# A change to a kernel

A Trainium2 kernel in raw Bass. Each change is traced through the code before it is run; then its result is given, and at the end why.

## The inputs

From the reference program:

~~~python
kernel_name = 'mk_adaln_ffn_d2_seqx_r4_9d0da3'
~~~

The reference program's inputs, by name, type and shape:

~~~text
x: float32 [64, 64, 1024]
cond_128: float32 [64, 128]
fside_S_0: float32 [64]
L0_cond_W0: float32 [128, 128]
L0_cond_b0: float32 [128]
L0_cond_W1: float32 [128, 128]
L0_cond_b1: float32 [128]
L0_cond_W2: float32 [128, 8]
L0_cond_b2: float32 [8]
L0_cond_weight: float32 [8, 64, 64, 1]
L0_cond_bias_k: float32 [8, 64]
L0_ffn_weight: float32 [1024, 1024]
L0_ffn_lora_A: float32 [8, 1024, 16]
L0_ffn_lora_B: float32 [8, 16, 1024]
L0_ffn_gw1: float32 [32, 1024]
L0_ffn_gb1: float32 [32]
L0_ffn_ln_gamma: float32 [32]
L0_ffn_ln_beta: float32 [32]
L0_ffn_gw2: float32 [8, 32]
L0_ffn_gb2: float32 [8]
L1_cond_weight: float32 [64, 16, 9]
L1_cond_c_weight: float32 [64, 128]
L1_ffn_W: float32 [1024, 1024]
L1_ffn_b: float32 [1024]
L1_ffn_Wq: float32 [256, 1024]
L1_ffn_Wk: float32 [256, 1024]
L1_ffn_A: float32 [8, 16, 1024]
L1_ffn_Bm: float32 [8, 1024, 16]
~~~

## The kernel

This version passes the check below. Parts that the changes do not touch are left out, as marked.

~~~python
from contextlib import ExitStack
import numpy as np
import concourse.bass as bass
from concourse import mybir
P = 128
B, C, D = 64, 64, 1024
J = D // P
TILES = B * C // P
E, R = 8, 16
ER = E * R
HG = 32
GRP, GC = 4, 16
TAPS, PAD = 9, 4
KATT, HID, EMB = 8, 128, 128
CAPACITY = int(3.0 * B * C / E)
ALPHA0 = 1.0 / R
LN_EPS = 1e-05
DK = 32
SCALE1 = float(1.0 / np.sqrt(DK))
OUT0 = HG + ER + D
COLS0 = [384, 416, 384]
START0 = [0, 384, 800, OUT0]
BANK0, WIDE0 = COLS0[0], COLS0[1]
QK = E * DK
BANKS1 = [(0, 320), (320, 640), (640, 1152), (1152, 1664)]
OUT1 = 1664
ROW = ER + D
TMP0, Y0 = HG, HG + ER
END = HG + ROW
AHEAD, XB = 3, 4
SPLIT = BANK0 - HG
S = J
W = P + 1
WS = 3 * P // 2
BG = 2 * GRP
ALU = mybir.AluOpType
ACT = mybir.ActivationFunctionType
# ... lines 38 to 40 left out
X = mybir.AxisListType.X
def program(nc, a, out):
    with ExitStack() as ctx:
        def sb(name, shape, dt=F32):
            return ctx.enter_context(nc.sbuf_tensor(name, shape, dt))
        def psum(name, shape):
            return ctx.enter_context(nc.psum_tensor(name, shape, F32))
        def sem(name):
            return ctx.enter_context(nc.semaphore(name))
        def pair(name):
            return [sem(f"{name}0"), sem(f"{name}1")]
        spill = nc.dram_tensor("spill", (B * C, ROW), F32, kind="Internal").ap()
        cond_rows = nc.dram_tensor("cond_rows", (B, C), F32, kind="Internal").ap()
        x1_round = nc.dram_tensor("x1_round", (2, 2, P, D // 2), F32, kind="Internal").ap()
        def f32(ap):
            return ap.bitcast(F32)
        def positions(u, h):
            return x1_round[u, h].rearrange("(b c) (s i) -> (c s) b i", c=GC, i=P)
        weights = sb("weights", [P, J * OUT1 * 2], F32R)
        w0 = [weights[:, J * 2 * START0[k]:J * 2 * START0[k + 1]].rearrange("p (j s n) -> p j s n", j=J, s=2)
              for k in range(3)]
        w1 = weights[:, :].rearrange("p (j s n) -> p j s n", j=J, s=2)
# ... lines 63 to 65 left out
        yh, yl = (part[:, s, :].rearrange("p (k n) -> p k n", k=3) for s in range(2))
        X0 = J * 2 * OUT0
        wide = weights[:, X0 - 512:X0]
        xs = weights[:, X0:X0 + 4 * D].rearrange("p (b s j t) -> p b s j t", b=2, s=2, j=J)
# ... lines 70 to 74 left out
        xo = sb("xo", [P, 2, D])
        row = sb("row", [P, 2, OUT0])
        row_last = xo[:, 1, 0:OUT0 - BANK0]
        staging = sb("staging", [P, 2 * OUT1 + E * (HG + 1)])
        stage = staging[:, 0:2 * OUT1].rearrange("p (u n) -> p u n", u=2)
# ... lines 80 to 93 left out
        ones = sb("ones", [P, P], F32R)
        wsum = sb("wsum", [P, OUT0])
        biased = sb("biased", [P, OUT0])
        aggc = sb("aggc", [P, TILES])
        b1bc = wsum[:, 0:D]
# ... lines 99 to 123 left out
        tmp01 = mixf[:, 0:2 * ER].rearrange("p (t e) -> p t e", t=2)
        y01 = (whole[:, :, :].rearrange("p j t -> p (j t)"), biased[:, 0:D])
        hw = mixf[:, 320:448].rearrange("p (e r) -> p e r", e=E)
        hw_hl = sb("hw_hl", [P, 2 * P], F32R)
# ... lines 128 to 132 left out
        def set_halves(part_of, h, w):
            n = part_of * 6 + h * 3 + w
            return [sets[n][:, 0:P], sets[n][:, P:2 * P]] if n < len(sets) else last_set
# ... lines 136 to 143 left out
        def by_batch(t):
            return isinstance(t, int) and t < 2
        def run_of(t, part_of, b, g):
            g0, flat = [r for r in runs01[t][part_of, b] if r[0] <= g][-1]
            return flat[:, (g - g0) * WS:(g - g0 + 1) * WS]
        def stationary(t, part_of, h, g, w):
            if by_batch(t):
                return run_of(t, part_of, h, g)[:, 64 * w:64 * w + P]
            return set_halves(part_of, h, w)[g]
        def z_blocks(w):
            return z[:, :, :].rearrange("p (b g) w -> p b g w", b=2)[:, :, :, w:w + P - 1:2]
        def tokens_of(t, tokens, h):
            if by_batch(t):
                return tokens[:, :, 64 * h:64 * h + 64]
            return tokens[:, :, :].rearrange("p j (b t) -> p j b t", b=2)[:, :, :, 32 * h:32 * h + 32]
        ps = psum("ps", [P, 8, 512])
        BY0, BM0, BC = (4, 5, 7), (1, 2, 3), (0, 6)
        BM_END = (4, 6)
# ... lines 162 to 169 left out
        CPACK = 754
# ... lines 171 to 183 left out
        last_in = sem("last_in")
# ... lines 185 to 188 left out
        biased0, biased12 = sem("biased0"), sem("biased12")
        row_ready0, row_ready12 = sem("row_ready0"), sem("row_ready12")
        mix_terms, mix_ready = sem("mix_terms"), sem("mix_ready")
        def banks(name):
            return [sem(f"{name}_{k}") for k in range(3)]
# ... lines 194 to 216 left out
        def half_x(t, h):
            return xo[:, t, 512 * h:512 * h + 512].rearrange("p (j t) -> p j t", j=4)
        def later(t, n):
            return not isinstance(t, int) or t >= n
        def tiles(eng, body, head=2, tail=2):
            for t in range(head):
                body(t, t % 2, t // 2)
            with eng.Fori(head // 2, (TILES - tail) // 2) as it:
                for u in range(2):
                    body(it * 2 + u, u, it)
            for t in range(TILES - tail, TILES):
                body(t, t % 2, t // 2)
        def periods(eng, body):
            for t in range(8):
                body(t, t % XB, t // 2)
            with eng.Fori(2, 6) as it:
                for b in range(XB):
                    body(it * XB + b, b, it * 2 + b // 2)
            for t in range(24, TILES - AHEAD):
                body(t, t % XB, t // 2)
        def item(t, k):
            return (k - 1) * AHEAD + t - (TILES - AHEAD)
        def is_end(t, k):
            return isinstance(t, int) and t >= TILES - AHEAD and k > 0
        CATCH_UP = 24
        def routed(t):
            return t + 2 if isinstance(t, int) and t > CATCH_UP else t + 1
        def y_slot(t, k):
            if isinstance(t, int) and k == 0 and t in (1, 2):
                return t
            return (1, 2)[item(t, k) % 2] if is_end(t, k) else k
        def slot_before(t, k):
            if isinstance(t, int) and t < 3 and k == 0:
                return None
            if at(t, 0):
                return 0, k
            if is_end(t, k):
                i = item(t, k)
                return (i + 1, TILES - AHEAD - 1) if i < 2 else (1 + (i - 2) // AHEAD, TILES - AHEAD + (i - 2) % AHEAD)
            return k, t - 1
        def mix_bank(t, k):
            if k == 0 and isinstance(t, int) and t in (1, 2):
                return BC[2 - t]
            return BM_END[item(t, k) % 2] if is_end(t, k) else BM0[k]
        def row_part(t, u, k):
            lo, hi = START0[k], START0[k + 1]
            return row_last[:, lo - BANK0:hi - BANK0] if at(t, TILES - 1) and k > 0 else row[:, u, lo:hi]
        def tw_bank(t):
            if isinstance(t, int) and t < 2:
                return BP1[t]
            return BQ[2] if at(t, 2) else BQ[1]
        def x1_row(t, u):
            return y01[t] if isinstance(t, int) and t < 2 else row[:, u, Y0:END]
        def at(t, n):
            return isinstance(t, int) and t == n
        def before_end(t, n):
            return not isinstance(t, int) or t + n < TILES
# ... lines 274 to 281 left out
        NCH = len(chunks)
        by_pool = (N_LB0, N_CONV, N_LB1, N1, N1 + 4)
        buffers = [stage[:, k // 4, k % 4 * BANK0:k % 4 * BANK0 + BANK0] for k in range(J)] + \
                  [stage[:, k, 0:4 * WIDE0] for k in range(2)] + \
                  [xo[:, :, :].rearrange("p u d -> p (u d)")[:, 0:4 * WIDE0], stage[:, 0, :], stage[:, 1, :]]
        THIRD = N1 + 1
# ... lines 288 to 290 left out
        before = [{8: [0, 1, 2, 3], 9: [4, 5, 6, 7], 11: [8], N0: [9, 11], N0 + 1: [11]}.get(n) or
                  [m for m in range(n) if where[m] == where[n]][-1:] for n in range(NCH)]
        aside = {4: N_LB0, 5: N_CONV, 6: N_LB1, 7: N1}
        def low_of(n):
            mine = [len(parts_of(m)) for m in range(n + 1) if (m in by_pool) == (n in by_pool)]
            return (stage_lo_pool if n in by_pool else stage_lo), sum(mine)
        def highs(n):
            return sum(len(parts_of(m)) for m in range(n + 1))
        def parts_of(n):
            src, hi, lo = chunks[n]
            if n != THIRD:
                return [(src, staged(n), hi, lo)]
            ends = [0, D, D + C * KATT, OUT1]
            free = [xo[:, 0, :], consts[:, 0:C * KATT], attc[:, :, :].rearrange("p t k -> p (t k)")]
            return [(src[:, a0:a1], to[:, 0:a1 - a0], hi[:, a0:a1], lo[:, a0:a1])
                    for a0, a1, to in zip(ends, ends[1:], free)]
        def staged(n):
            shape = chunks[n][1].shape[1:]
            size = int(np.prod(shape))
            flat = buffers[where[n]][:, 0:size]
            if len(shape) == 1:
                return flat
            return flat.rearrange("p (k n) -> p k n", k=shape[0]) if len(shape) == 2 else \
                flat.rearrange("p (m g n) -> p m g n", m=shape[0], g=shape[1])
        block = ctx.enter_context(nc.Block())
        @block.sync
        def _(sp):
            def chunk(n):
                for m in before[n]:
                    sp.wait_ge(*low_of(m))
                for src, to, _, _ in parts_of(n):
                    sp.dma_start(to, src).then_inc(stage_in[where[n]], 16)
            def load_xt(t, u):
                sp.dma_start(xo[:, u, :], a["xt"][bass.ts(t, P), :]).then_inc(xt_in[u], 16)
            def load_xr0(t, u):
                sp.dma_start(row[:, u, 0:BANK0], a["xr"][bass.ts(t, P), 0:BANK0]).then_inc(xr0_in[u], 16)
            def load_xr12(t, u):
                dst = row_last[:, :] if at(t, TILES - 1) else row[:, u, BANK0:OUT0]
                landed = last_in if at(t, TILES - 1) else xr12_in[u]
                sp.dma_start(dst, a["xr"][bass.ts(t, P), BANK0:OUT0]).then_inc(landed, 16)
            def spill0(t, u):
                sp.dma_start(spill[bass.ts(t, P), 0:SPLIT], row[:, u, HG:BANK0]).then_inc(spilled0[u], 16)
            def spill12(t, u):
                src = row_last[:, :] if at(t, TILES - 1) else row[:, u, BANK0:OUT0]
                sp.dma_start(spill[bass.ts(t, P), SPLIT:ROW], src).then_inc(spilled12[u], 16)
            def load_bias(t, u):
                src = cond_rows.rearrange("b o -> (b o)")[bass.ts(t, P)]
                sp.dma_start(bias_in[:, u, :], src.unsqueeze(0).to_broadcast([P, P])).then_inc(bias_ld[u], 16)
# ... lines 339 to 356 left out
            sp.wait_ge(cond_dve, 6)
            sp.dma_start(cond_rows, ctxo).then_inc(cond_out, 16)
            sp.wait_ge(*low_of(10))
            load_xt(3, 1)
            load_xt(4, 0)
            sp.wait_ge(x_lo, 4)
            load_xt(5, 1)
            sp.wait_ge(cond_out, 16)
            load_bias(0, 0)
            load_bias(1, 1)
            for u in range(2):
                sp.wait_ge(mix_read[0], u + 1)
                spill0(u, u)
            sp.wait_ge(spilled0[0], 16)
            sp.wait_ge(counted, 1)
            load_xr0(2, 0)
            def counts(*values):
                return [v if isinstance(v, int) else sp.snap(v) for v in values]
            def x1_store(t, u):
                ready = counts(t * 2 + 1, t * 2 + 2)
                src = x1_row(t, u)
                if later(t, 2):
                    loaded_before, = counts(t * 32 - 32)
                    sp.wait_ge(z_in, loaded_before)
                    sp.sem_inc(passed_sp, 1)
                for h in range(2):
                    sp.wait_ge(x1_ready, ready[h])
                    q = slice(512 * h, 512 * h + 512)
                    sp.dma_start(x1_round[u, h], src[:, q]).then_inc(x1_out[h], 16)
            def z_load(t, u):
                out_done, split_before = counts(t * 16 + 16, t * 24)
                if at(t, 0):
                    sp.wait_ge(blank, 1)
                if later(t, 1):
                    sp.wait_ge(z_hi, split_before)
                    sp.wait_ge(z_lo, split_before)
                    sp.sem_inc(passed_sp, 1)
                for h in range(2):
                    sp.wait_ge(x1_out[h], out_done)
                    sp.sem_inc(passed_sp, 1)
                    w = 1 - h
                    sp.dma_start(z[64 * h:64 * h + 64, :, w:w + P], positions(u, h)).then_inc(z_in, 16)
            def phase_a(t, b, it):
                u = b % 2
                now, routed, ahead, more = counts(t, t + 2, t + AHEAD, t + 5)
                if later(t, 1):
                    sp.wait_ge(mix_read[2], now)
                    sp.sem_inc(passed_sp, 1)
                    spill12(t - 1, 1 - u)
                    left, = counts((it + u) * 16)
                    sp.wait_ge(spilled12[1 - u], left)
                    sp.sem_inc(passed_sp, 1)
                load_xr12(t + 1, 1 - u)
                sp.wait_ge(mix_read[0], ahead)
                sp.sem_inc(passed_sp, 1)
                spill0(t + 2, u)
                left, = counts((it + u + 1) * 16)
                sp.wait_ge(spilled0[1 - u], left)
                sp.sem_inc(passed_sp, 1)
                sp.wait_ge(counted, routed)
                sp.sem_inc(passed_sp, 1)
                load_xr0(t + AHEAD, 1 - u)
                if before_end(t, 6):
                    sp.wait_ge(x_lo, more)
                    sp.sem_inc(passed_sp, 1)
                    load_xt(t + 6, u)
                if isinstance(t, int) and t + 1 in aside:
                    chunk(aside[t + 1])
            def load_row(t, u):
                sp.dma_start(row[:, u, HG:END], spill[bass.ts(t, P), :]).then_inc(row_in[u], 16)
            periods(sp, phase_a)
            first_end = TILES - AHEAD
            sp.wait_ge(x_lo, TILES)
            load_xr12(TILES - 1, 1)
            sp.wait_ge(mix_ready, TILES * 2)
            for k in range(2):
                sp.dma_start(tmp01[:, k, :], spill[k * P:k * P + P, 0:ER]).then_inc(tmp_in, 16)
            sp.dma_start(y01[0], spill[0:P, ER:ROW]).then_inc(row_in[0], 16)
            chunk(N1 + 1)
            chunk(N1 + 2)
            chunk(N1 + 3)
            sp.wait_ge(mix_read[2], first_end)
            spill12(first_end - 1, 0)
            sp.wait_ge(spilled12[0], (first_end + 1) // 2 * 16)
            load_xr12(TILES - 2, 0)
            sp.wait_ge(mix_read[0], TILES)
            spill0(TILES - 1, 1)
            sp.wait_ge(biased12, TILES)
            sp.dma_start(b1bc, a["b1"].to_broadcast([P, D])).then_inc(b1_in, 16)
            x1_store(0, 0)
            sp.wait_ge(row_ready12, TILES)
            sp.dma_start(y01[1], spill[P:2 * P, ER:ROW]).then_inc(row_in[1], 16)
            z_load(0, 0)
            chunk(N1 + 4)
            x1_store(1, 1)
            chunk(N1 + 5)
            z_load(1, 1)
            sp.wait_ge(mix_read[2], TILES - 2)
            spill12(TILES - 3, 1)
            sp.wait_ge(mix_read[2], TILES - 1)
            spill12(TILES - 2, 0)
            chunk(N1 + 6)
            sp.wait_ge(spilled12[0], TILES // 2 * 16)
            sp.wait_ge(spilled0[0], TILES // 2 * 16)
            load_row(2, 0)
            sp.wait_ge(mix_read[2], TILES)
            spill12(TILES - 1, 1)
            chunk(N1 + 7)
            sp.wait_ge(spilled12[1], TILES // 2 * 16)
            sp.wait_ge(spilled0[1], TILES // 2 * 16)
            def next_row(t, u):
                added, left = counts(t * 2 - 2, t * 16 - 16)
                sp.wait_ge(xb_ready, added)
                for h in range(2):
                    sp.wait_ge(x1_out[h], left)
                    sp.sem_inc(passed_sp, 1)
                load_row(t, u)
            def next_bias(t, u):
                read_before, = counts(t * 8 - 8)
                sp.wait_ge(conv_read, read_before)
                sp.sem_inc(passed_sp, 1)
                load_bias(t, u)
            def phase_b(t, u, it):
                if before_end(t, 2):
                    next_bias(t + 2, u)
                    x1_store(t + 2, u)
                if before_end(t, 3):
                    next_row(t + 3, 1 - u)
                if before_end(t, 2):
                    z_load(t + 2, u)
                if at(t, TILES - 1):
                    for h in range(2):
                        sp.wait_ge(y_read, t * 2 + h + 1)
                        q = slice(512 * h, 512 * h + 512)
                        sp.dma_start(out[bass.ts(t, P), q], xo[:, u, q]).then_inc(last_stored[h], 16)
                    return
                twice, = counts(t * 2 + 2)
                sp.wait_ge(y_read, twice)
                sp.sem_inc(passed_sp, 1)
                sp.dma_start(out[bass.ts(t, P), :], xo[:, u, :]).then_inc(stored[u], 16)
            tiles(sp, phase_b, tail=4)
            for u in range(2):
                sp.wait_ge(stored[u], (TILES // 2 - u) * 16)
                sp.wait_ge(last_stored[u], 16)
        @block.gpsimd
        def _(pool):
            pool.memset(f32(ones[:, :]), 1.0).then_inc(zeroed, 1)
            pool.memset(eps[:, :], LN_EPS).then_inc(zeroed, 1)
            pool.memset(f32(mix_hl[:, :, :, :]), 0.0).then_inc(zeroed, 1)
            pool.memset(count[:, :], 0.0).then_inc(zeroed, 1)
            def mix_product(t):
                if later(t, 1):
                    pool.wait_ge(mix_ready, t * 2)
                    pool.sem_inc(passed_pool, 1)
                coef = attc[:, bass.ds(t, 1), :].to_broadcast([P, C, KATT])
                pool.tensor_tensor(mixw[:, :, :], attw[:, :, :], coef, ALU.mult).then_inc(mix_terms, 1)
            def row_init0(t, u, it):
                pool.wait_ge(biased0, t + 1)
                pool.wait_ge(xr0_in[u], it * 16 + 16)
                dst = row[:, u, 0:BANK0]
                pool.tensor_tensor(dst, dst, biased[:, 0:BANK0], ALU.add).then_inc(row_ready0, 1)
            def row_init12(t, u, it):
                pool.wait_ge(biased12, t + 1)
                if at(t, TILES - 1):
                    pool.wait_ge(last_in, 16)
                else:
                    pool.wait_ge(xr12_in[u], it * 16 + 16)
                dst = row_last[:, :] if at(t, TILES - 1) else row[:, u, BANK0:OUT0]
                pool.tensor_tensor(dst, dst, biased[:, BANK0:OUT0], ALU.add).then_inc(row_ready12, 1)
            def split_lo(n):
                pool.wait_ge(stage_hi, highs(n))
                _, hi, lo = chunks[n]
                pool.tensor_tensor(lo, staged(n), f32(hi), ALU.subtract).then_inc(stage_lo_pool, 1)
            pool.wait_ge(consts_in, 16)
            pool.wait_ge(attc_ready, 1)
            row_init0(0, 0, 0)
            row_init0(1, 1, 0)
            row_init12(0, 0, 0)
            row_init0(2, 0, 1)
            def phase_a(t, b, it):
                u = b % 2
                if before_end(t, 4):
                    mix_product(t + 4)
                row_init12(t + 1, 1 - u, it + u)
                if before_end(t, 3):
                    row_init0(t + 3, 1 - u, it + 1 + u)
                if isinstance(t, int) and t in aside:
                    split_lo(aside[t])
                if at(t, 2):
                    pool.memset(z[:, :, :], 0.0).then_inc(blank, 1)
            pool.wait_ge(cond_out, 16)
            periods(pool, phase_a)
            pool.wait_ge(tmpw_ready, 1)
            row_init12(TILES - 2, 0, TILES // 2 - 1)
            row_init12(TILES - 1, 1, TILES // 2 - 1)
            pool.wait_ge(b1_in, 16)
            def phase_b(t, u, it):
                if at(t, 0):
                    pool.wait_ge(*low_of(THIRD))
                if at(t, 1):
                    split_lo(N1 + 4)
                    pool.wait_ge(z_lo, 48)
                    pool.wait_ge(spilled12[1], TILES // 2 * 16)
                pool.wait_ge(x1_ready, t * 2 + 2)
                if later(t, 2):
                    pool.wait_ge(stored[u], it * 16)
                src = x1_row(t, u)
                natural = xo[:, u, :].rearrange("p (i j) -> p j i", j=J)
                for h in range(2):
                    q = slice(512 * h, 512 * h + 512)
                    pool.tensor_tensor(natural[:, PAD * (1 - h):PAD * (1 - h) + J // 2, :],
                                       src[:, q].rearrange("p (s i) -> p s i", i=P),
                                       b1bc[:, q].rearrange("p (s i) -> p s i", i=P), ALU.add).then_inc(xb_ready, 1)
            tiles(pool, phase_b, tail=4)
        @block.scalar
        def _(act):
            def split_hi(n):
                act.wait_ge(stage_in[where[n]], 16 * turn[n] * len(parts_of(n)))
                if n == N1 + 1:
                    act.wait_ge(main_done[0], TILES)
                if n in (N1 + 2, N1 + 3):
                    act.wait_ge(main_done[1], TILES)
                if n == N1 + 4:
                    act.wait_ge(main_done[2], TILES - 2)
                if n > N1 + 4:
                    act.wait_ge(main_done[2], TILES)
                if n == N1 + 5:
                    act.wait_ge(conv_done, 2)
                for _, whole_part, hi, _ in parts_of(n):
                    act.activation(hi, whole_part, ACT.Copy).then_inc(stage_hi, 1)
            def x_high(t, b, it):
                act.wait_ge(xt_in[b % 2], it * 16 + 16)
                if later(t, XB):
                    act.wait_ge(main_done[2], t - AHEAD)
                act.activation(x_hl[b][0], xo[:, b % 2, :].rearrange("p (j t) -> p j t", j=J),
                               ACT.Copy).then_inc(x_hi, 1)
            def y_high(t, k):
                act.wait_ge(main_done[k], t + 1)
                previous = slot_before(t, k)
                if previous is not None:
                    act.wait_ge(mix_done[previous[0]], previous[1] + 1)
                slot = y_slot(t, k)
                act.activation(yh[:, slot, 0:COLS0[k]], ps[:, BY0[slot], 0:COLS0[k]], ACT.Copy).then_inc(y_hi[k], 1)
            def bias0_of(t):
                if later(t, 1):
                    act.wait_ge(row_ready0, t)
                    act.sem_inc(passed_act, 1)
                act.activation(biased[:, 0:BANK0], wsum[:, 0:BANK0], ACT.Copy,
                               scale=aggc[:, bass.ds(t, 1)]).then_inc(biased0, 1)
            def bias12_of(t):
                if later(t, 1):
                    act.wait_ge(row_ready12, t)
                    act.sem_inc(passed_act, 1)
                act.activation(biased[:, BANK0:OUT0], wsum[:, BANK0:OUT0], ACT.Copy,
                               scale=aggc[:, bass.ds(t, 1)]).then_inc(biased12, 1)
            def column_sums(k):
                act.wait_ge(wsum_done, k + 1)
                act.activation(wsum[:, START0[k]:START0[k + 1]], ps[:, BM0[k], 0:COLS0[k]],
                               ACT.Copy).then_inc(wsum_ready, 1)
            def root(t):
                act.wait_ge(var_ready, t + 1)
                act.activation(sc[:, 0:1], mv[:, 1:2], ACT.Sqrt, bias=eps[:, 0:1]).then_inc(std_ready, 1)
            act.wait_ge(zeroed, 2)
            act.activation(sc[:, 7:8], eps[:, :], ACT.Gelu).then_inc(tables, 1)
            act.wait_ge(warmed, 3)
            act.dma_start(xo[:, 0, 512:D], a["xt"][0:P, 512:D]).then_inc(xt_in[0], 16)
            act.wait_ge(first_in, 16)
            act.activation(x_hl[0][0][:, 0:4, :], half_x(0, 0), ACT.Copy).then_inc(first_hi, 1)
            for n in range(4):
                split_hi(n)
            act.wait_ge(xt_in[0], 16)
            act.activation(x_hl[0][0][:, 4:8, :], half_x(0, 1), ACT.Copy).then_inc(x_hi, 1)
            for n in range(4, 8):
                split_hi(n)
            act.wait_ge(cond_in, 16)
            act.wait_ge(cond_pe, 1)
            act.activation(h1, ps[:, BC[0], 0:B], ACT.Gelu, bias=cb0).then_inc(cond_act, 1)
            act.wait_ge(second_in, 16)
            act.activation(x_hl[1][0][:, 0:4, :], half_x(1, 0), ACT.Copy).then_inc(first_hi, 1)
            act.wait_ge(cond_pe, 2)
            act.activation(h2, ps[:, BC[1], 0:B], ACT.Gelu, bias=cb1).then_inc(cond_act, 1)
            act.wait_ge(xt_in[1], 16)
            act.activation(x_hl[1][0][:, 4:8, :], half_x(1, 1), ACT.Copy).then_inc(x_hi, 1)
            act.activation(sc[:, 6:7], eps[:, :], ACT.Exp).then_inc(tables, 1)
            act.wait_ge(cond_dve, 2)
            act.activation(ex, lg, ACT.Exp, bias=am[:, 0:1]).then_inc(cond_act, 1)
            y_high(0, 0)
            x_high(2, 2, 1)
            column_sums(0)
            split_hi(8)
            split_hi(9)
            y_high(1, 0)
            act.wait_ge(cond_pe, 7)
            for h in range(2):
                q = slice(64 * h, 64 * h + 64)
                pick = ps[q, BC[1], 192:192 + B].rearrange("p (t two) -> p two t", two=2)[:, h, :]
                act.activation(aggc[q, :], pick, ACT.Copy).then_inc(aggc_ready, 1)
            act.wait_ge(wsum_ready, 1)
            act.wait_ge(aggc_ready, 2)
            bias0_of(0)
            split_hi(10)
            y_high(2, 0)
            split_hi(11)
            bias0_of(1)
            column_sums(1)
            x_high(3, 3, 1)
            bias0_of(2)
            y_high(0, 1)
            root(0)
            column_sums(2)
            act.wait_ge(wsum_ready, 3)
            bias12_of(0)
            def phase_a(t, b, it):
                if later(t, 2):
                    y_high(t + 2, 0)
                if at(t, 0):
                    y_high(0, 2)
                bias12_of(t + 1)
                if later(t, 1):
                    y_high(t, 1)
                    root(routed(t))
                    y_high(t, 2)
                if before_end(t, XB):
                    x_high(t + XB, b, it + 2)
                if at(t, 0):
                    y_high(3, 0)
                    root(1)
                if before_end(t, AHEAD):
                    bias0_of(t + AHEAD)
                if isinstance(t, int) and t in aside:
                    split_hi(aside[t])
                if at(t, CATCH_UP):
                    root(t + 2)
            periods(act, phase_a)
            def tw_high(t):
                act.wait_ge(tw_t, t + 1)
                if later(t, 1):
                    act.wait_ge(lora0, t * 2)
                act.activation(tw_h, ps[:, tw_bank(t), 0:P], ACT.Copy).then_inc(tw_hi, 1)
            def z_high(t):
                if at(t, 0):
                    act.wait_ge(main_done[1], TILES)
# ... lines 699 to 714 left out
            def conv_high(t, u):
                for h in range(2):
                    act.wait_ge(conv_read, t * 8 + h * 4 + 4)
                    if h == 0 and later(t, 2):
                        act.wait_ge(y_done, t * 2 - 2)
                    act.activation(tokens_of(t, lhs_h[:, u], h), tokens_of(t, whole, h), ACT.Copy).then_inc(cv_hi, 1)
            def q_copy(t):
                act.wait_ge(q_done, t + 1)
                if later(t, 1):
                    act.wait_ge(hw_ready, t * 2)
                act.activation(qs, ps[:, BQ[0], 0:320], ACT.Copy).then_inc(q_copied, 1)
            def soft_exp(t):
                act.wait_ge(sm_max, t + 1)
                act.activation(e8[:, :], s8[:, :], ACT.Exp, bias=sc[:, 5:6], scale=SCALE1).then_inc(sm_exp, 1)
            def hw_high(t):
                act.wait_ge(hw_t, t + 1)
                if later(t, 1):
                    act.wait_ge(y_done, t * 2)
                act.activation(hw_h, ps[:, BQ[0], 384:512], ACT.Copy).then_inc(hw_hi, 1)
            y_high(TILES - 1, 0)
            bias12_of(TILES - 2)
            root(TILES - 1)
            act.activation(sc[:, 6:7], eps[:, :], ACT.Exp).then_inc(tables, 1)
            y_high(TILES - 3, 1)
            act.wait_ge(counted, TILES)
            act.activation(gex[:, :], dv_all[:, :], ACT.Exp).then_inc(gexp, 1)
            split_hi(N1 + 1)
            y_high(TILES - 2, 1)
            tw_high(0)
            bias12_of(TILES - 1)
            y_high(TILES - 1, 1)
            split_hi(N1 + 2)
            tw_high(1)
            split_hi(N1 + 3)
            y_high(TILES - 3, 2)
            z_high(0)
            y_high(TILES - 2, 2)
            split_hi(N1 + 4)
            conv_high(0, 0)
            y_high(TILES - 1, 2)
            split_hi(N1 + 5)
            z_high(1)
            def phase_b(t, u, it):
                if at(t, 0):
                    split_hi(N1 + 6)
                if before_end(t, 2):
                    tw_high(t + 2)
                if at(t, 0):
                    split_hi(N1 + 7)
                q_copy(t)
                soft_exp(t)
                if before_end(t, 1):
                    conv_high(t + 1, 1 - u)
                hw_high(t)
                if before_end(t, 2):
                    z_high(t + 2)
            tiles(act, phase_b, tail=4)
        @block.vector
        def _(dve):
            links = {"base": 0, "n": 0}
            def restart(base):
                links["base"], links["n"] = base, 0
            def link(ins, alone=False):
                links["n"] += 1
                ins.then_inc(link_s, 1)
                dve.wait_ge(link_s, links["base"] + links["n"])
                if alone:
                    dve.sem_inc(passed_dve, 1)
            def split_lo(n, first=0, count=3):
                dve.wait_ge(stage_hi, highs(n))
                for _, whole_part, hi, lo in parts_of(n)[first:first + count]:
                    dve.tensor_tensor(lo, whole_part, f32(hi), ALU.subtract).then_inc(stage_lo, 1)
            def mix_matrix(t, b):
                if later(t, XB):
                    dve.wait_ge(mix_terms, t - AHEAD)
                    dve.wait_ge(mix_done[2], t - AHEAD)
                else:
                    coef = attc[:, t:t + 1, :].to_broadcast([P, C, KATT])
                    link(dve.tensor_tensor(mixw[:, :, :], attw[:, :, :], coef, ALU.mult))
                link(dve.tensor_reduce(mixs[:, :], mixw[:, :, :], X, ALU.add))
                for h in range(2):
                    q = slice(64 * h, 64 * h + 64)
                    link(dve.tensor_copy(mix_hl[q, b, 0, q], mixs[q, :]))
                for h in range(2):
                    q = slice(64 * h, 64 * h + 64)
                    dve.tensor_tensor(mix_hl[q, b, 1, q], mixs[q, :], f32(mix_hl[q, b, 0, q]),
                                      ALU.subtract).then_inc(mix_ready, 1)
            def x_low(t, b):
                dve.wait_ge(x_hi, t + 1)
                hi, lo = x_hl[b]
                dve.tensor_tensor(lo, xo[:, b % 2, :].rearrange("p (j t) -> p j t", j=J), f32(hi),
                                  ALU.subtract).then_inc(x_lo, 1)
            def y_low(t, k):
                dve.wait_ge(y_hi[k], t + 1)
                slot, n = y_slot(t, k), COLS0[k]
                dve.tensor_tensor(yl[:, slot, 0:n], ps[:, BY0[slot], 0:n], f32(yh[:, slot, 0:n]),
                                  ALU.subtract).then_inc(y_lo[k], 1)
            def evict(t, u, k):
                dve.wait_ge(mix_done[k], t + 1)
                dve.wait_ge(row_ready0 if k == 0 else row_ready12, t + 1)
                dst = row_part(t, u, k)
                dve.tensor_tensor(dst, ps[:, mix_bank(t, k), 0:dst.shape[1]], dst, ALU.add).then_inc(mix_read[k], 1)
            def route(t, u, between=None):
                hg = row[:, u, 0:HG]
                oh = oh_all[:, t, :] if isinstance(t, int) else oh_all[:, bass.ds(t, 1), :].rearrange("p a e -> p (a e)")
                dv = dv_all[:, t:t + 1] if isinstance(t, int) else dv_all[:, bass.ds(t, 1)]
                dve.wait_ge(mix_read[0], t + 1)
                link(dve.bn_stats(stats[:, :], hg), alone=True)
                dve.bn_aggr(mv[:, :], stats[:, :]).then_inc(var_ready, 1)
                dve.wait_ge(std_ready, t + 1)
                link(dve.reciprocal(sc[:, 1:2], sc[:, 0:1]))
                link(dve.scalar_tensor_tensor(hg, hg, mv[:, 0:1], gam, ALU.subtract, ALU.mult))
                link(dve.scalar_tensor_tensor(hg, hg, sc[:, 1:2], bet, ALU.mult, ALU.add))
                link(dve.scalar_tensor_tensor(gated[:, :, 0:HG], hg[:, None, :].to_broadcast([P, E, HG]), 0.0, gw2,
                                              ALU.max, ALU.mult))
                link(dve.tensor_reduce(gate[:, :], gated[:, :, :], X, ALU.add), alone=True)
                if between is not None:
                    y_low(*between)
                link(dve.max(top[:, :], gate[:, :]), alone=True)
                link(dve.max_index(idx[:, :], top[:, :], gate[:, :]))
                link(dve.tensor_copy(idf[:, :], idx[:, 0:2]))
                link(dve.tensor_tensor(oh.rearrange("p (k e) -> p k e", k=2), iota[:, None, :].to_broadcast([P, 2, E]),
                                       idf[:, :, None].to_broadcast([P, 2, E]), ALU.is_equal))
                link(dve.tensor_tensor(dv, top[:, 1:2], top[:, 0:1], ALU.subtract))
                dve.tensor_tensor(count[:, :], count[:, :], oh, ALU.add).then_inc(counted, 1)
                dve.wait_ge(counted, t + 1)
            MIX_LINKS, ROUTE_LINKS = 3, 11
            A_LINKS = MIX_LINKS + ROUTE_LINKS
            dve.memset(f32(wide), 1.0).then_inc(wide_set, 1)
            dve.wait_ge(first_hi, 1)
            dve.tensor_tensor(x_hl[0][1][:, 0:4, :], half_x(0, 0), f32(x_hl[0][0][:, 0:4, :]),
                              ALU.subtract).then_inc(first_lo, 1)
            for n in range(4):
                split_lo(n)
            dve.wait_ge(x_hi, 1)
            dve.tensor_tensor(x_hl[0][1][:, 4:8, :], half_x(0, 1), f32(x_hl[0][0][:, 4:8, :]),
                              ALU.subtract).then_inc(x_lo, 1)
            for n in range(4, 8):
                split_lo(n)
            dve.wait_ge(first_hi, 2)
            dve.tensor_tensor(x_hl[1][1][:, 0:4, :], half_x(1, 0), f32(x_hl[1][0][:, 0:4, :]),
                              ALU.subtract).then_inc(first_lo, 1)
            dve.wait_ge(cond_pe, 3)
            dve.tensor_tensor(lg, ps[0:B, BC[0], 64:64 + KATT], cb2, ALU.add).then_inc(cond_dve, 1)
            dve.wait_ge(cond_dve, 1)
            dve.tensor_reduce(am[:, 0:1], lg, X, ALU.max, negate=True).then_inc(cond_dve, 1)
            dve.wait_ge(x_hi, 2)
            dve.tensor_tensor(x_hl[1][1][:, 4:8, :], half_x(1, 1), f32(x_hl[1][0][:, 4:8, :]),
                              ALU.subtract).then_inc(x_lo, 1)
            dve.wait_ge(cond_act, 3)
            restart(0)
            link(dve.tensor_reduce(am[:, 1:2], ex, X, ALU.add))
            link(dve.reciprocal(am[:, 2:3], am[:, 1:2]))
            dve.tensor_scalar(att, ex, am[:, 2:3], None, ALU.mult).then_inc(cond_dve, 1)
            dve.wait_ge(cond_dve, 3)
            dve.tensor_tensor(att_m, att[:, None, :].to_broadcast([B, TILES, KATT]),
                              batch_tile[:, :, None].to_broadcast([B, TILES, KATT]), ALU.mult).then_inc(cond_dve, 1)
            x_low(2, 2)
            dve.wait_ge(cond_pe, 5)
            dve.tensor_copy(attT, ps[0:KATT, BC[1], 64:64 + B]).then_inc(cond_dve, 1)
            dve.tensor_tensor(ctxo, ps[0:B, BC[1], 128:128 + C], fs_bc, ALU.add).then_inc(cond_dve, 1)
            dve.wait_ge(cond_pe, 6)
            dve.tensor_copy(attc[:, :, :].rearrange("p t k -> p (t k)"),
                            ps[:, BC[0], 128:128 + TILES * KATT]).then_inc(attc_ready, 1)
            dve.wait_ge(zeroed, 4)
            dve.wait_ge(consts_in, 16)
            dve.wait_ge(attc_ready, 1)
            restart(2)
            mix_matrix(0, 0)
            split_lo(8)
            split_lo(9)
            y_low(0, 0)
            y_low(1, 0)
            split_lo(10)
            mix_matrix(1, 1)
            split_lo(11)
            y_low(2, 0)
            mix_matrix(2, 2)
            evict(0, 0, 0)
            evict(1, 1, 0)
            x_low(3, 3)
            y_low(0, 1)
            dve.wait_ge(gates_in, 16)
            link(dve.tensor_copy(gated[:, :, HG:HG + 1], gb2[:, :, None]))
            route(0, 0)
            A_BASE = 2 + AHEAD * (MIX_LINKS + 1) + 1 + ROUTE_LINKS
            assert links["n"] == A_BASE - 2, links["n"]
            def links_before(t):
                caught_up = isinstance(t, int) and t > CATCH_UP
                return A_BASE + t * A_LINKS + (1 if later(t, 1) else 0) + (ROUTE_LINKS if caught_up else 0)
# ... lines 905 to 947 left out
            def x1_add(t, u):
                base = x1_row(t, u)
                if isinstance(t, int) and t < 2:
                    dve.wait_ge(row_in[t], 16)
                for h in range(2):
                    dve.wait_ge(lora0, t * 2 + h + 1)
                    q = slice(512 * h, 512 * h + 512)
                    dve.tensor_tensor(base[:, q], ps[:, BP0[h], :], base[:, q], ALU.add).then_inc(x1_ready, 1)
            def gates(t, u, it):
                first = isinstance(t, int) and t < 2
                src = tmp01[:, t, :] if first else row[:, u, TMP0:TMP0 + ER]
                wexp = oh_all[:, bass.ds(t, 1), 0:E].rearrange("p a e -> p (a e)")
                if first:
                    dve.wait_ge(tmp_in, 32)
                else:
                    dve.wait_ge(row_in[u], it * 16 + 16)
                if later(t, 1):
                    dve.wait_ge(tw_t, t)
                dve.tensor_tensor(tmpw[:, :, :], src.rearrange("p (e r) -> p e r", e=E),
                                  wexp[:, :, None].to_broadcast([P, E, R]), ALU.mult).then_inc(tmpw_ready, 1)
            def tw_low(t):
                dve.wait_ge(tw_hi, t + 1)
                dve.tensor_tensor(tw_l, ps[:, tw_bank(t), 0:P], f32(tw_h), ALU.subtract).then_inc(tw_lo, 1)
# ... lines 971 to 999 left out
            def conv_read_low(t, u, it):
# ... lines 1001 to 1004 left out
                for h in range(2):
# ... lines 1006 to 1012 left out
                    if by_batch(t):
                        parts = ps[:, pair0:pair0 + 2, :].rearrange("p k (g s n) -> p (k g) s n", g=2, s=2)
                        part0, part1 = (parts[:, :, s].rearrange("p g (r o) -> p g r o", r=J) for s in range(2))
                        dst = whole[:, :, 64 * h:64 * h + 64].rearrange("p r (g o) -> p g r o", g=GRP)
                        add = bias_in[:, u, 64 * h:64 * h + 64].rearrange("p (g o) -> p g o", g=GRP)
                        dve.tensor_tensor(dst, part0, add[:, :, None, :].to_broadcast([P, GRP, J, GC]),
                                          ALU.add).then_inc(conv_part, 4)
                        dve.wait_ge(conv_part, t * 8 + h * 4 + 4)
                        dve.tensor_tensor(dst, part1, dst, ALU.add).then_inc(conv_read, 4)
                        if at(t, 0) and h == 0:
                            evict(T2, 0, 2)
                        continue
                    parts = ps[:, pair0:pair0 + 2, :].rearrange("p g (k s r o) -> p g k s r o", k=2, s=2, r=J)
                    where_to = whole[:, :, :].rearrange("p r (b g o) -> p b g r o", b=2, g=GRP)[:, :, 2 * h:2 * h + 2]
                    add = bias_in[:, u, :].rearrange("p (b g o) -> p b g o", b=2, g=GRP)[:, :, 2 * h:2 * h + 2]
                    for b in range(2):
                        for k in range(2):
                            q, to = slice(64 * b, 64 * b + 64), slice(64 * k, 64 * k + 64)
                            dve.tensor_tensor(where_to[to, b], parts[q, :, k, 0],
                                              add[to, b, :, None, :].to_broadcast([64, 2, J, GC]),
                                              ALU.add).then_inc(conv_part, 1)
                    dve.wait_ge(conv_part, t * 8 + h * 4 + 4)
                    for b in range(2):
                        for k in range(2):
                            q, to = slice(64 * b, 64 * b + 64), slice(64 * k, 64 * k + 64)
                            dve.tensor_tensor(where_to[to, b], parts[q, :, k, 1], where_to[to, b],
                                              ALU.add).then_inc(conv_read, 1)
                for h in range(2):
                    dve.wait_ge(cv_hi, t * 2 + h + 1)
# ... lines 1042 to 1048 left out
            dve.wait_ge(gexp, 1)
            link(dve.tensor_scalar(gg[:, :, 1], gex[:, :], 1.0, None, ALU.add))
            link(dve.reciprocal(gg[:, :, 0], gg[:, :, 1]))
            link(dve.tensor_tensor(gg[:, :, 1], gex[:, :], gg[:, :, 0], ALU.mult))
# ... lines 1053 to 1056 left out
            link(dve.tensor_tensor(oh_all[:, :, :], oh_all[:, :, :],
                                   allow[:, None, :].to_broadcast([P, TILES, 2 * E]), ALU.mult))
            link(dve.tensor_tensor(oh_all[:, :, 0:E], oh_all[:, :, 0:E], oh_all[:, :, E:2 * E], ALU.add))
            B_BASE = links_before(TILES - AHEAD) + links["n"]
            gates(0, 0, 0)
# ... lines 1062 to 1084 left out
            S_LINKS = 6
            def experts(t):
# ... lines 1087 to 1089 left out
                link(dve.tensor_tensor(prod[:, :, :], ps[:, BQ[1], 0:QK].rearrange("p (e d) -> p e d", e=E),
                                       qs[:, 0:QK].rearrange("p (e d) -> p e d", e=E), ALU.mult))
                link(dve.tensor_reduce(s8[:, :], prod[:, :, :], X, ALU.add))
                link(dve.tensor_reduce(sc[:, 6:7], s8[:, :], X, ALU.max))
                dve.tensor_scalar(sc[:, 5:6], sc[:, 6:7], -SCALE1, None, ALU.mult).then_inc(sm_max, 1)
                dve.wait_ge(sm_exp, t + 1)
                link(dve.tensor_reduce(sc[:, 6:7], e8[:, :], X, ALU.add))
                link(dve.reciprocal(sc[:, 6:7], sc[:, 6:7]))
                link(dve.tensor_scalar(w8[:, :], e8[:, :], sc[:, 6:7], None, ALU.mult))
# ... lines 1099 to 1106 left out
            def hw_low(t):
                dve.wait_ge(hw_hi, t + 1)
                dve.tensor_tensor(hw_l, ps[:, BQ[0], 384:512], f32(hw_h), ALU.subtract).then_inc(hw_lo, 1)
            def y_out(t, u):
                for h in range(2):
                    dve.wait_ge(y_done, t * 2 + h + 1)
                    if h == 0:
                        dve.wait_ge(xb_ready, t * 2 + 2)
                    o = xo[:, u, 512 * h:512 * h + 512]
                    dve.tensor_tensor(o, ps[:, BQ[2 + h], :], o, ALU.add).then_inc(y_read, 1)
            def phase_b(t, u, it):
                if at(t, 0):
# ... lines 1119 to 1138 left out
        def _(pe):
            def split_product(out_ap, lhs, rhs, first=True, last=True):
                pe.matmul(out_ap, lhs[0], rhs[0], start=first, stop=False, skip_group_check=True)
                pe.matmul(out_ap, lhs[0], rhs[1], start=False, stop=False, skip_group_check=True)
                return pe.matmul(out_ap, lhs[1], rhs[0], start=False, stop=last, skip_group_check=True)
            def keep_warm(n):
                for _ in range(n):
                    pe.matmul(ps[:, BC[1], :], ones[:, :], wide, start=True, stop=True,
                              skip_group_check=True).then_inc(warmed, 1)
# ... lines 1148 to 1167 left out
            def column_sums(k):
                n = COLS0[k]
                for j in range(J):
                    if j % 4 == 0:
                        pe.wait_ge(*low_of(6 + k * 2 + j // 4))
                    for s in range(2):
                        mm = pe.matmul(ps[:, BM0[k], 0:n], ones[:, :], w0[k][:, j, s, :],
                                       start=(j == 0 and s == 0), stop=(j == J - 1 and s == 1), skip_group_check=True)
                mm.then_inc(wsum_done, 1)
            def first_bank():
                (hi, lo), product, sums = x_hl[0], ps[:, BY0[0], 0:BANK0], ps[:, BM0[0], 0:BANK0]
                for j in range(J):
                    w_hi, w_lo, first, last = w0[0][:, j, 0, :], w0[0][:, j, 1, :], j == 0, j == J - 1
# ... lines 1181 to 1249 left out
            def phase_a(t, b, it):
                main(t, b, 1)
                if at(t, 0):
                    mix(1, 1, 0)
                    column_sums(2)
                mix(t + 2, (b + 2) % XB, 0)
                main(t, b, 2)
                mix(t, b, 1)
                main(t + AHEAD, (b + AHEAD) % XB, 0)
                mix(t, b, 2)
            periods(pe, phase_a)
            def tw_turn(t):
                pe.wait_ge(tmpw_ready, t + 1)
                pe.transpose(ps[:, tw_bank(t), 0:P], tmpw[:, :, :].rearrange("p e r -> p (e r)"), eye[:, :]).then_inc(tw_t, 1)
            def lora_first(t):
                pe.wait_ge(tw_hi, t + 1)
                pe.wait_ge(tw_lo, t + 1)
                if later(t, 1):
                    if at(t, 1):
                        pe.wait_ge(x1_ready, 2)
                    else:
                        pe.wait_ge(conv_read, t * 8 - 8)
                for h in range(2):
                    q = slice(512 * h, 512 * h + 512)
                    split_product(ps[:, BP0[h], :], (tw_h, tw_l), (lb0_h[:, q], lb0_l[:, q])).then_inc(lora0, 1)
            def conv(t, h):
# ... lines 1276 to 1278 left out
                if by_batch(t):
                    for g in range(GRP):
                        dst = ps[:, (BP1, BP0)[h][g // 2], (g % 2) * 256:(g % 2) * 256 + 256]
                        for m in range(2):
                            both = conv_hl[:, 1 - m, g, :, :].rearrange("p s n -> p (s n)")
                            pe.matmul(dst, stationary(t, 0, h, g, m), both, start=(m == 0), stop=False,
                                      skip_group_check=True)
                            mm = pe.matmul(dst[:, 0:P], stationary(t, 1, h, g, m), conv_hl[:, 1 - m, g, 0, :],
                                           start=False, stop=(m == 1), skip_group_check=True)
                    mm.then_inc(conv_done, 1)
                    return
                for g in range(2):
                    dst = ps[:, (BP1, BP0)[h][g], :].rearrange("p (k s n) -> p k s n", k=2, s=2)
                    both = conv_hl[:, :, 2 * h + g, :, :]
                    for w, out_k, rows in ((1, slice(0, 2), slice(0, 2)), (0, slice(0, 1), slice(1, 2)),
                                           (2, slice(1, 2), slice(0, 1))):
                        pe.matmul(dst[:, out_k], stationary(t, 0, h, g, w), both[:, rows], start=(w == 1), stop=False,
                                  skip_group_check=True)
                        mm = pe.matmul(dst[:, out_k, 0, :], stationary(t, 1, h, g, w), both[:, rows, 0, :], start=False,
                                       stop=(w == 2), skip_group_check=True)
                mm.then_inc(conv_done, 1)
            def second(t, u, k, j0, j1, done=None):
                lo, hi = BANKS1[k]
                for n in range(j0, j1):
                    j = n
                    if at(t, 0):
                        j = order1[n]
                        pe.wait_ge(*low_of(N1 + n))
                    mm = split_product(ps[:, BQ[k], 0:hi - lo], (lhs_h[:, u, j, :], lhs_l[:, u, j, :]),
                                       (w1[:, j, 0, lo:hi], w1[:, j, 1, lo:hi]), n == 0, n == J - 1 and k < 2)
                if done is not None:
                    mm.then_inc(done, 1)
# ... lines 1311 to 1400 left out
def by_position(w):
    w = w.reshape(w.shape[:-1] + (P, J))
    w = np.concatenate([w[..., J - PAD:], w[..., :J - PAD]], axis=-1)
    return np.swapaxes(w, -1, -2).reshape(w.shape[:-2] + (D,))
def laid_out(v):
    f = {k: np.ascontiguousarray(np.asarray(w)) for k, w in v.items()}
    rows = f["x"].reshape(B * C, D)
    a = {"xt": rows.reshape(TILES, P, J, P).transpose(0, 3, 2, 1).reshape(TILES * P, D),
         "xr": np.concatenate([np.tile(f["L0_ffn_gb1"], (B * C, 1)), np.zeros((B * C, ER), rows.dtype),
                               by_position(rows)], axis=1)}
    bias_k = np.zeros((P, 2 * C), np.float32)
    bias_k[0:KATT] = np.tile(f["L0_cond_bias_k"], (1, 2))
# ... lines 1413 to 1422 left out
    a["consts"] = np.concatenate([np.concatenate([attw, attw]), np.eye(P, dtype=np.float32),
                                  np.tile(np.arange(E, dtype=np.float32), (P, 1))], axis=1)
    cols0 = [f["L0_ffn_gw1"].T, f["L0_ffn_lora_A"].transpose(1, 0, 2).reshape(D, ER), by_position(f["L0_ffn_weight"].T)]
    cols0 = np.concatenate(cols0, axis=1).reshape(J, P, OUT0).transpose(1, 0, 2)
    for k in range(3):
        a[f"w0_{k}"] = cols0[:, :, START0[k]:START0[k + 1]]
    a["lb0"] = by_position(f["L0_ffn_lora_B"].reshape(ER, D))
    a["gvec"] = np.concatenate([f["L0_ffn_ln_gamma"], f["L0_ffn_ln_beta"],
# ... lines 1431 to 1446 left out
def kernel(**inputs):
    import concourse.bacc as bacc
    from concourse.bass_utils import run_bass_kernel_spmd
    arrays = laid_out(inputs)
    nc = bacc.Bacc("TRN2", target_bir_lowering=False, num_devices=1, dynamic_dma_scratch_size=4096)
    a = {n: nc.dram_tensor(f"in_{n}", w.shape, mybir.dt.from_np(w.dtype), kind="ExternalInput").ap()
         for n, w in arrays.items()}
    out = nc.dram_tensor("out_x", (B * C, D), F32, kind="ExternalOutput").ap()
    program(nc, a, out)
    r = run_bass_kernel_spmd(nc, [{f"in_{n}": w for n, w in arrays.items()}], core_ids=[0])
    return r.results[0]["out_x"].reshape(B, C, D)
~~~

## The check

Each version is built for the chip and then run in the instruction-level simulator with its race detector on. The run must end, and the outputs must be finite and agree with the reference within bounds. A version can fail by a data race, a semaphore race, a deadlock, NaN or inf, wrong values, a read of memory that it has not written, or a refusal by the build. The simulator fills memory that was never written with NaN and refuses most reads of bytes that still belong to an earlier tile.

## Change 1, to the kernel above

~~~diff
--- before.py
+++ after.py
@@ -444,7 +444,7 @@
             sp.wait_ge(biased12, TILES)
             sp.dma_start(b1bc, a["b1"].to_broadcast([P, D])).then_inc(b1_in, 16)
             x1_store(0, 0)
-            sp.wait_ge(row_ready12, TILES)
+            sp.wait_ge(row_ready12, TILES * 2)
             sp.dma_start(y01[1], spill[P:2 * P, ER:ROW]).then_inc(row_in[1], 16)
             z_load(0, 0)
             chunk(N1 + 4)
@@ -521,8 +521,9 @@
                     pool.wait_ge(last_in, 16)
                 else:
                     pool.wait_ge(xr12_in[u], it * 16 + 16)
-                dst = row_last[:, :] if at(t, TILES - 1) else row[:, u, BANK0:OUT0]
-                pool.tensor_tensor(dst, dst, biased[:, BANK0:OUT0], ALU.add).then_inc(row_ready12, 1)
+                for k in (1, 2):
+                    dst = row_part(t, u, k)
+                    pool.tensor_tensor(dst, dst, biased[:, START0[k]:START0[k + 1]], ALU.add).then_inc(row_ready12, 1)
             def split_lo(n):
                 pool.wait_ge(stage_hi, highs(n))
                 _, hi, lo = chunks[n]
@@ -605,7 +606,7 @@
                                scale=aggc[:, bass.ds(t, 1)]).then_inc(biased0, 1)
             def bias12_of(t):
                 if later(t, 1):
-                    act.wait_ge(row_ready12, t)
+                    act.wait_ge(row_ready12, t * 2)
                     act.sem_inc(passed_act, 1)
                 act.activation(biased[:, BANK0:OUT0], wsum[:, BANK0:OUT0], ACT.Copy,
                                scale=aggc[:, bass.ds(t, 1)]).then_inc(biased12, 1)
@@ -811,7 +812,10 @@
                                   ALU.subtract).then_inc(y_lo[k], 1)
             def evict(t, u, k):
                 dve.wait_ge(mix_done[k], t + 1)
-                dve.wait_ge(row_ready0 if k == 0 else row_ready12, t + 1)
+                if k == 0:
+                    dve.wait_ge(row_ready0, t + 1)
+                else:
+                    dve.wait_ge(row_ready12, t * 2 + k)
                 dst = row_part(t, u, k)
                 dve.tensor_tensor(dst, ps[:, mix_bank(t, k), 0:dst.shape[1]], dst, ALU.add).then_inc(mix_read[k], 1)
             def route(t, u, between=None):
~~~

### Trace

1. The hunks, in order.
   - Sync: the wait before the load of `y01[1]` goes from `row_ready12 >= TILES` to `TILES * 2`. `y01[1]` is `biased[:, 0:D]`.
   - Pool, `row_init12`: one add over `BANK0:OUT0` becomes two, k = 1 and k = 2. Each uses `row_part(t, u, k)` and `biased[:, START0[k]:START0[k + 1]]`, and each increments `row_ready12` by 1.
   - Scalar, `bias12_of`: the wait goes from `t` to `t * 2`.
   - Vector, `evict`: k = 0 still waits on `row_ready0 >= t + 1`. k = 1 and 2 now wait on `row_ready12 >= t * 2 + k`.

2. Shapes of the two adds. `OUT0` = 32 + 128 + 1024 = 1184 and `START0` = [0, 384, 800, 1184]. For k = 1 the columns are 384:800, 416 wide; for k = 2 they are 800:1184, 384 wide. Together they cover 384:1184, which is the old `BANK0:OUT0`, with no gap and no overlap. `biased` has `OUT0` columns, so its slices have the same widths. For t = 31, `row_part` gives `row_last[:, 0:416]` and `row_last[:, 416:800]`, and `row_last` is 800 wide. Every operand is F32 in SBUF, so Pool may access it.

3. Does `row_part` pick the right buffer for a loop tile? `at(t, TILES - 1)` requires `isinstance(t, int)`, so a register tile gives `row[:, u, lo:hi]`, which is what the old line gave. In `phase_a`, `row_init12(t + 1, 1 - u, it + u)` passes a Python integer for `u`. `row_part` and `at` are defined in `program` before any block body is traced. The names resolve.

4. Counts on Pool. The calls are `row_init12(0, 0, 0)`, then t + 1 for t = 0..27, which is tiles 1..28. Of the last group, `TILES - 2` = 30 and `TILES - 1` = 31 are printed after the loop. `periods` runs t = 0..7, then it = 2..5 with four tiles each (8..23), then 24..27. That leaves tile 29 to be accounted for.

5. Correction to step 4: inside `phase_a` the last call is `row_init12(28)`, and the printed tail starts at 30, so tile 29 has no printed call on Pool, yet the pool waits `biased12 >= t + 1`. On Scalar, `bias12_of(t + 1)` likewise ends at 28, and the printed tail is `bias12_of(TILES - 2)` and `bias12_of(TILES - 1)`, 30 and 31. The constant must settle this: `TILES` = 64 * 64 / 128 = 32, `AHEAD` = 3, `TILES - AHEAD` = 29. The final Python range is `range(24, 29)`, so t reaches 28 and the calls cover tiles 1..29. With 0, 30 and 31 that makes 32 tiles, hence 64 increments. `TILES * 2` = 64 is met exactly after the last add.

6. Is the Sync wait strong enough for overwriting `biased`? 64 means both adds of tile 31 have completed, so the last Pool reads of `biased[:, 384:1184]` are over. The columns 0:384 belong to `row_init0`, whose last call comes earlier on Pool (tile 31 at t = 28). Pool starts instructions in order on each core, and an instruction completes when all eight cores are done, so a later completion covers the earlier reads. The overwrite is ordered.

7. `bias12_of(t)` rewrites `biased[:, 384:1184]`. Tile 0 has no wait. For tile 1 the wait is 2, met by both adds of tile 0. For tile 9 it is 18, and for tile 31 it is 62. With the old value `t` it would have released too early; `t * 2` means every add of tiles 0..t-1 is done. Could Pool run ahead and fill the count with a later tile? Each call first waits on `biased12 >= t + 1`, and the activation that supplies it comes after this very wait. So the count cannot pass 2t before the wait is met.

8. `evict` by hand. Tile 0: k = 1 waits for 1, k = 2 for 2. Tile 1: 3 and 4. Tile 9: 19 and 20. Tile 31: 63 and 64. Pool issues k = 1 before k = 2, so count 2t + 1 means columns 384:800 are written, and 2t + 2 means 800:1184 are written.
   Can the k = 2 add complete before the k = 1 add, so that 2t + 1 stands for the wrong part? The Trainium skill's page on the GPSIMD engine says a core starts instruction N+1 only once it finishes its share of N, and an instruction completes when all eight cores are done. Completion therefore follows issue order, and the count identifies the part.

9. New concurrency: Vector's `evict(t, u, 1)` may now run while Pool still adds part 2. Vector reads and writes `row[:, u, 384:800]` and reads PSUM; Pool reads and writes `row[:, u, 800:1184]` and reads `biased`. The bytes are disjoint, for `row_last` as well (0:416 against 416:800). Pool touches no PSUM. The two engines can contend for the shared port, which costs only time.

10. Within Pool, the two adds share no bytes: different `row` columns, different `biased` columns. The warning about stale reads between successive Pool instructions does not apply, and each core works on its own partitions anyway.

11. Spills and loads. `spill12(t)` waits on `mix_read[2]`, incremented by `evict(t, ., 2)`. That needs row count 2t + 2, so both adds precede it. `load_xr12` into that slot follows `spilled12`. Is the spill also behind `evict(t, ., 1)`? The order of those calls on Vector lies partly in left-out lines, which the diff does not alter.

12. Semaphore race: `row_ready12` has one incrementing engine, and the waits are threshold waits on a rising count, as `x1_ready >= t * 2 + 1` is against two successive increments in `x1_store`. The peak is 64. In loops `t * 2 + k` is an expression of the same form as `t * 2 + h + 1` in `y_out`. It adds register expressions in the Vector loop; the Trainium skill does not say how many fit.

13. Deadlock: evict k = 1 now needs less than before, and k = 2 needs the whole pair as before. `bias12_of` needs the earlier tiles only, as before. No new cycle appears. Any use of `row_ready12` in left-out lines (`main`, `mix`, Vector's `phase_a`) cannot be seen; the printed uses are all rescaled.

14. Weighing: the riskiest new access is Vector's evict of part 1 beside Pool's add of part 2, closed by `dve.wait_ge(row_ready12, t * 2 + k)` and the disjoint `START0` columns. Counts end at 64 on every consumer. The forecast is a pass, with small doubt over unseen users of the semaphore and register pressure.

Verdict before the run: it passes the check (chance of passing: 90 in 100).

### Result

The version passed the check. It also gave the right result on a Trainium2 chip.

## Why change 1 passed

A near version failed with a data race:

~~~text
RaceCondition: Single-core race (core 0)
WRITE(biased) without proper synchronization with prior op READ(biased) which is Pool instruction #137, but this WRITE is only synchronized with Pool instructions through #136. The current op is SDMA packets on HWDGE queue of SP (qSPDynamicHW) engines 0,1,2,3,4,5,6,7,8,9,10,11,12,13,14,15 (#191 on engine 0).
Prior Instruction I-1165 :  PL TensorTensor wait:S[last_in]>=16 out=[dt.float32@xo_set+1024:[[2048, 128], [1, 416]]] in=[dt.float32@xo_set+1024:[[2048, 128], [1, 416]], dt.float32@biased_set+384:[[1184, 128], [1, 416]]] op=AluOpType.add  update:S[row_ready12]++1
[cut]
~~~

From that version to this one:

~~~diff
--- before.py
+++ after.py
@@ -445,5 +445,5 @@
             sp.dma_start(b1bc, a["b1"].to_broadcast([P, D])).then_inc(b1_in, 16)
             x1_store(0, 0)
-            sp.wait_ge(row_ready12, TILES)
+            sp.wait_ge(row_ready12, TILES * 2)
             sp.dma_start(y01[1], spill[P:2 * P, ER:ROW]).then_inc(row_in[1], 16)
             z_load(0, 0)
~~~

The easiest place to break is the reuse of `biased`. `y01[1]` is `biased[:, 0:D]`, so the load into it overwrites columns 0:1024, and Pool's `row_init12` reads 384:1024 of them. The line that keeps it right is `sp.wait_ge(row_ready12, TILES * 2)`. Two adds for each of 32 tiles give 64 increments, so 64 means that both adds of tile 31 are complete.

The near version waited for `TILES`, 32, a count already reached after tile 15. Its message names a read of `biased_set+384`, 416 wide, with `wait:S[last_in]>=16`: tile 31's k = 1 add, Pool #137. The SP load was ordered through #136. That much likely comes from `sp.wait_ge(biased12, TILES)`: `bias12_of(31)` waits for `row_ready12` 62, both adds of tile 30. The k = 2 add of tile 31 also reads columns 800:1024 of the overwritten range; the message does not name it.

The rule, from the message and the code: where a semaphore wait guards an overwrite, its count must cover the last reader. The other rescaled waits hold too. `bias12_of` waits for `t * 2`, and `evict` for `t * 2 + k`, with the parts of a row in disjoint columns and Pool completing them in issue order.

The trace in hindsight. The forecast was right. Steps 5 and 6 decided it: 32 calls, 64 increments, and the load of `y01[1]` after the last add. Step 4's "24..27" is false and step 5 corrects it: `range(24, 29)` runs to 28, so tiles 1 to 29 are covered. Step 12 is false in "two successive increments in `x1_store`": `x1_store` waits on `x1_ready`, and the increments stand in `x1_add`. Step 14 ranked the evict beside the Pool add as riskiest; the near run failed at the place of step 6 instead. Its "Counts end at 64 on every consumer" is false for Scalar, whose last wait, in `bias12_of(31)`, is for 62. Step 9's "can contend for the shared port" is false for this evict: it has one input in PSUM and one in SBUF, and the Trainium skill's page on SBUF says that a Vector instruction with at most one SBUF input, outside the 2-port modes (which `tensor_tensor` does not have), does not contend with Pool. Steps 11 and 13 leaned on left-out lines. The pass settles step 12's doubt about register expressions in the build, and shows that no unseen use of the semaphore failed the check.

To carry over. When one semaphore increment per tile becomes two, rescale every wait on it, including a one-off wait on another queue that guards reuse of the buffer the split instruction reads.
